# A change to a kernel

A Trainium2 kernel in Tile. Each change is traced through the code before it is run; then its result is given, and at the end why.

## The inputs

From the reference program:

~~~python
kernel_name = 'mk_gnn_resnorm_d1_gnn_r8_859a8e'
_drawn_inputs = setup_inputs
def setup_inputs(seed: int=0):
    np.random.seed(seed)
    _w = jnp.asarray
    def _rec_inputs():
        import jax
        import jax.numpy as jnp
        _gk = jax.random.key(seed)
        x = -0.0003713 + 1 * jax.random.normal(jax.random.fold_in(_gk, 1), (12500, 128), jnp.float32)
        src = jax.random.randint(jax.random.fold_in(_gk, 2), (200000,), 0, 12500, jnp.int32)
        dst = jax.random.randint(jax.random.fold_in(_gk, 3), (200000,), 0, 12500, jnp.int32)
        _o = jnp.argsort(dst, stable=True)
        src = src[_o]
        dst = dst[_o]
        edge_type_8 = jax.random.randint(jax.random.fold_in(_gk, 12), (200000,), 0, 8, jnp.int32)
        return (x, src, dst, edge_type_8)
    x, src, dst, edge_type_8 = _rec_inputs()
    def _L0_gnn_setup():
        import jax, jax.numpy as jnp
        import numpy as np
        N_NODES = 12500
        N_EDGES = 200000
        HIDDEN = 128
        N_REL = 8
        N_BASES = 8
        N_LAYERS = 2
        def _rgcn_conv(x, src, dst, et, basis, comp, root, bias):
            W = jnp.einsum('rb,bio->rio', comp, basis)
            xw = jnp.einsum('ni,rio->nro', x, W)
            msgs = xw[src, et]
            seg = dst * N_REL + et
            summed = jax.ops.segment_sum(msgs, seg, num_segments=N_NODES * N_REL)
            cnt = jax.ops.segment_sum(jnp.ones((msgs.shape[0],), x.dtype), seg, num_segments=N_NODES * N_REL)
            mean = summed / jnp.maximum(cnt, 1.0)[:, None]
            agg = mean.reshape(N_NODES, N_REL, HIDDEN).sum(axis=1)
            return agg + x @ root + bias
        key = jax.random.key(seed)
        ks = jax.random.split(key, 8)
        x = jax.random.normal(ks[0], (N_NODES, HIDDEN), dtype=jnp.float32)
        edge_index = jax.random.randint(ks[1], (2, N_EDGES), 0, N_NODES, dtype=jnp.int64)
        edge_type = jax.random.randint(ks[2], (N_EDGES,), 0, N_REL, dtype=jnp.int64)
        s = 1.0 / np.sqrt(HIDDEN)
        basis = jax.random.normal(ks[3], (N_LAYERS, N_BASES, HIDDEN, HIDDEN), dtype=jnp.float32) * s
        comp = jax.random.normal(ks[4], (N_LAYERS, N_REL, N_BASES), dtype=jnp.float32) * (1.0 / np.sqrt(N_BASES))
        root = jax.random.normal(ks[5], (N_LAYERS, HIDDEN, HIDDEN), dtype=jnp.float32) * s
        bias = jnp.zeros((N_LAYERS, HIDDEN), dtype=jnp.float32)
        return {'x': x, 'edge_index': edge_index, 'edge_type': edge_type, 'basis': basis, 'comp': comp, 'root': root, 'bias': bias}
    _L0_gnn_all = _L0_gnn_setup()
    _L0_gnn_in = {k: v for k, v in _L0_gnn_all.items() if k in ('basis', 'comp', 'root', 'bias')}
    del _L0_gnn_all
    return {'x': x, 'src': src, 'dst': dst, 'edge_type_8': edge_type_8, 'L0_gnn_basis': _L0_gnn_in['basis'], 'L0_gnn_comp': _L0_gnn_in['comp'], 'L0_gnn_root': _L0_gnn_in['root'], 'L0_gnn_bias': _L0_gnn_in['bias']}
def setup_inputs(seed=0):
    import zlib
    import numpy as np
    out = dict(_drawn_inputs(seed))
    spreads = {'L0_gnn_bias': (0.0, 0.1)}
    factors = {}
    for name, (base, spread) in spreads.items():
        noise = np.random.default_rng([zlib.crc32(name.encode()), seed]).standard_normal(out[name].shape)
        drawn = base * np.exp(spread * noise) if base else spread * noise
        out[name] = jnp.asarray(drawn.astype(out[name].dtype))
    for name, factor in factors.items():
        out[name] = (out[name] * factor).astype(out[name].dtype)
    return out
~~~

## The kernel

This version passes the check below. Parts that the changes do not touch are left out, as marked.

~~~python
from contextlib import ExitStack
import concourse.bass as bass
import concourse.tile as tile
from concourse import mybir
from concourse.masks import make_identity
from concourse._compat import with_exitstack
F32 = mybir.dt.float32
F16 = mybir.dt.float16
I32 = mybir.dt.int32
U8 = mybir.dt.uint8
BF16 = mybir.dt.bfloat16
AF = mybir.ActivationFunctionType
ALU = mybir.AluOpType
AX = mybir.AxisListType
PSUM = bass.MemoryType.PSUM
DRAM = bass.MemoryType.DRAM
# ... lines 17 to 30 left out
):
    nc = tc.nc
    P = 128
    N, D = x.shape
    E = src.shape[0]
    L, NB = basis.shape[0], basis.shape[1]
    R = comp.shape[1]
    NT = (N + P - 1) // P
# ... lines 39 to 47 left out
    const = ctx.enter_context(tc.tile_pool(name="g_const", bufs=1))
    dram = ctx.enter_context(tc.tile_pool(name="g_dram", bufs=1, space=DRAM))
# ... lines 50 to 54 left out
    with tc.tile_pool(name="g_edges", bufs=1) as ep:
# ... lines 56 to 67 left out
        nc.vector.scalar_tensor_tensor(key_f, fa, float(R), etf, op0=ALU.mult, op1=ALU.add)
# ... lines 69 to 74 left out
        nc.vector.scalar_tensor_tensor(hk_f, fb, float(R), etf, op0=ALU.mult, op1=ALU.add)
# ... lines 76 to 79 left out
    earlier = const.tile([P, P], F32, name="earlier")
    nc.vector.tensor_scalar(earlier, jmp, 0.0, None, op0=ALU.is_lt)
# ... lines 82 to 101 left out
    w_sb = const.tile([P, L, R + 1, D], F32, name="w_sb")
# ... lines 103 to 107 left out
    def weights():
        with tc.tile_pool(name="g_wload", bufs=1) as wp:
# ... lines 110 to 197 left out
        last = l == L - 1
# ... lines 199 to 251 left out
    with tc.tile_pool(name="g_cntp", bufs=1, space=PSUM) as cp:
        cnt = cp.tile([P, 2, 512], F32, name="cnt")
        with tc.tile_pool(name="g_zp", bufs=1) as zp:
# ... lines 255 to 267 left out
class Plan:
    def __init__(self, tc, lanes):
        nc = tc.nc
        self.engines = {"PE": nc.tensor, "ACT": nc.scalar, "DVE": nc.vector, "POOL": nc.gpsimd, "SP": nc.sync}
# ... lines 272 to 283 left out
    def mark(self, eng):
        self.signals[eng].add(self.count[eng])
    def add(self, eng, emit, reads=(), writes=(), lane=None, n=1, after=()):
# ... lines 287 to 305 left out
        if lane is not None:
# ... lines 307 to 311 left out
            step = 16 * n
        else:
            proc, step = eng, 1
            if eng == "PE":
                raw.pop(eng, None)
                war.pop(eng, None)
# ... lines 318 to 338 left out
        self.count[proc] += step
# ... lines 340 to 345 left out
    last = None
    banks = ("ps", "py", "po", "pt", "ct")
    def emit(self):
        value = {e: {a: i + 1 for i, a in enumerate(sorted(s))} for e, s in self.signals.items()}
        end = max(i for i, op in enumerate(self.ops) if op[2] == "SP")
        for i, (proc, at, eng, emit, waits) in enumerate(self.ops):
# ... lines 352 to 355 left out
            ins = emit()
            if proc != eng:
                for x in ins if isinstance(ins, list) else [ins]:
                    x.then_inc(self.sems[proc], 16)
            elif at in value[eng]:
                ins.then_inc(self.sems[eng], 1)
    def landed(self, stores):
        for p in self.last:
            if (p[0] in ("hw", "aq")) == stores:
                self.engines["SP"].wait_ge(self.sems[p], self.count[p])
class Ring:
    def __init__(self, pool, n, shape, dtype, name):
        self.name, self.at = name, 0
        self.tiles = n if pool is None else [pool.tile(shape, dtype, name=f"{name}{i}") for i in range(n)]
    def take(self):
        i = self.at
        self.at = (i + 1) % len(self.tiles)
        return self.tiles[i], (self.name, i)
@with_exitstack
def ordered_path(
# ... lines 376 to 385 left out
    bias: bass.AP,
    out: bass.AP,
):
    nc = tc.nc
    P = 128
    N, D = x.shape
    E = src.shape[0]
    L, NB = basis.shape[0], basis.shape[1]
    R = comp.shape[1]
    NT = (N + P - 1) // P
# ... lines 396 to 414 left out
    S = 8
# ... lines 416 to 423 left out
    DONE = NT - 4
# ... lines 425 to 428 left out
    NGR = NT // 3
    SIZE = [3] * (NGR - NT % 3) + [4] * (NT % 3)
# ... lines 431 to 434 left out
    GU = TU * BU
# ... lines 436 to 438 left out
    LATER = NT - 6
# ... lines 440 to 449 left out
    assert D == P and R * K == P and B == BF + 1 and 1 < TL and LAST < P and BF % 4 == 0 and Q == G and N % 2 == 0
    assert ROUTED[-1] < NQ - 4 and LATER % TURN == 0 and SORT + NR + 8 < NG - 16
    assert NTL * BU == NGR and NU * TU == NTL and sum(SIZE) == NT and NGR * CAP <= 8 * P
    main = slice(HALO, HALO + P)
    const = ctx.enter_context(tc.tile_pool(name="const", bufs=1))
    dram = ctx.enter_context(tc.tile_pool(name="dram", bufs=1, space=DRAM))
    psum = ctx.enter_context(tc.tile_pool(name="psum", bufs=1, space=PSUM))
    def keep(shape, dtype, name):
        return const.tile(shape, dtype, name=name)
# ... lines 459 to 464 stand in the diff
    w = keep([P, B * P], F32, "w")
    near = keep([P, B * P], F32, "near")
    pos = keep([P, B, 2 * R], F32, "pos")
    w_sb = keep([P, L, R + 1, D], F32, "w_sb")
    bias_t = keep([P, L], F32, "bias_t")
    eps = keep([P, 1], F32, "eps")
# ... lines 471 to 486 left out
    b_f = early(L * NB * D, F32, "b_sb", [("b_sb", l) for l in range(L)])
# ... lines 488 to 493 left out
    arena = keep([P, max(at, NT * P)], F32, "arena")
    hT = arena[:, :NT * P]
# ... lines 496 to 500 left out
    turns = Ring(None, [f(arena).rearrange("p (b c) -> p b c", b=4) for f in tu_f], None, None, "tu")
    eqs = Ring(None, [f(arena).rearrange("p (s b c) -> p s b c", s=S4, b=4) for f in eq_f], None, None, "eq")
    def h_cells(j):
        return [("h", j)] + [c for a, b, cells in over.values() if a < (j + 1) * P and b > j * P for c in cells]
    room = [NT * P]
    room_c = [c for a, b, cells in over.values() if b > NT * P for c in cells]
# ... lines 507 to 554 left out
    rows_r = Ring(const, AHEAD + 2, [P, Q, D], F32, "rows")
    dm_t = keep([P, 2, Q * 2 * P], F32, "dm")
    sT_r = Ring(const, 2, [P, R, G, K], F32, "sT")
    pl_r = Ring(const, 3, [P, 2 * P], F32, "pl")
    ys_r = Ring(const, 4, [P, D], F32, "ys")
    carry_r = Ring(const, 2, [P, P], F32, "carry")
# ... lines 561 to 563 left out
    yr_r = Ring(const, 2, [P, R, D], F32, "y_row")
    xg_r = Ring(const, 2, [P, S, D], F32, "x_g")
    wide_r = Ring(const, 2, [P, GN], F32, "wide")
    st_r = Ring(const, 2, [P, S, nc.vector.BN_STATS_DIM + nc.vector.BN_AGGR_DIM + 1], F32, "st")
    bank = psum.tile([P, 4 * P], I32, name="cols")
# ... lines 569 to 571 left out
    y_full = (psum.tile([P, 4, P], F32, name="y"), ("py", 0))
    y_b = [(y_full[0][:, 0, :], y_full[1])]
# ... lines 574 to 578 left out
    fix = keep([P, 3], F32, "fix")
    fix_i = keep([P, 1], I32, "fix_i")
    real = keep([P, B], F32, "real")
    part_f = keep([P, 1], F32, "part_f")
    span = keep([P, B], F32, "span")
    lsp = keep([P, 2], F32, "lsp")
# ... lines 585 to 590 stand in the diff
    by = {"SP": nc.sync, "ACT": nc.scalar}
    engine_of = {"SP": mybir.EngineType.SP, "ACT": mybir.EngineType.Activation}
    offsets = {}
    plan = Plan(tc, {"hw": 8, "aq": 4, "gq": 4, "sr": 8, "ar": 8})
    plan.seen, plan.last = {}, {}
    def vec(emit, reads=(), writes=()):
        plan.add("DVE", emit, reads, writes)
    def act(emit, reads=(), writes=()):
        plan.add("ACT", emit, reads, writes)
    def pe(emit, reads=(), writes=()):
        plan.add("PE", emit, reads, writes)
    def pool(emit, reads=(), writes=()):
        plan.add("POOL", emit, reads, writes)
    def load(out_t, in_t, reads=(), writes=(), q="SP"):
        e = nc.sync if q == "SP" else nc.scalar
        plan.add(q, lambda: e.dma_start(out_t, in_t), reads, writes, lane="hw" if q == "SP" else "aq")
# ... lines 607 to 610 left out
    def in_turn(emits):
        def emit():
            for e in emits:
# ... lines 614 to 622 left out
    y_done = [("y_d", j) for j in range(NT - 2)] + [("y_d", j, k) for j in (NT - 2, NT - 1) for k in (0, 1)]
    def single_lists(l):
        for i, (_, at_l, ts) in enumerate(SINGLES):
# ... lines 626 to 630 left out
            picked = ids[:, ts.start:ts.start + n * ts.step].rearrange("p (n k) -> p n k", k=ts.step)[:, :, 0]
# ... lines 632 to 634 left out
            plan.mark("DVE")
            load(bass.AP(tensor=off_d[i].tensor, offset=off_d[i].offset, ap=[[1, P], [P, n], [1, 1]]),
                 offs[i].unsqueeze(2), [("offs", i)], [("off", i)])
    def single_rows(l, o):
        for i, (e, at_l, ts) in enumerate(SINGLES):
# ... lines 640 to 642 left out
            for k, t in enumerate(ts):
                for c in range(P // RC):
                    if (t - ts.step - 2 * Q + c * ts.step * RC // P) // Q != o:
                        continue
                    b = hw_b[e][k % 2].bitcast(U8)
                    def emit(e=e, i=i, k=k, c=c, b=b, t8=t8):
                        a = c * RC % RL
                        if a == 0:
                            _, offsets[e] = nc.values_load_multi_w_load_instructions(
                                off_d[i][k:k + 1, c * RC:c * RC + RL], engines=[engine_of[e]],
                                min_val=0, max_val=4 * D * (t8.shape[0] - 1),
                                skip_runtime_bounds_check_because="sources and relations name rows of the table")
                        return [by[e].dma_start(b[c * RC + j:c * RC + j + 1, :], bass.AP(
                            tensor=t8.tensor, offset=offsets[e][a + j], ap=[[4 * D, 1], [1, 4 * D]]))
# ... lines 657 to 667 left out
    def gather(l, q):
# ... lines 669 to 672 left out
        t, cell = rows_r.take()
# ... lines 674 to 676 left out
        reads = [("idy" if l else "idx", b)]
# ... lines 678 to 685 left out
        def some(i0, i1):
            def emit():
                ins = []
                if fixes:
                    ins.append(nc.gpsimd.indirect_dma_start(
                        out=fix_rows, out_offset=None, in_=y_d,
                        in_offset=bass.IndirectOffsetOnAxis(ap=fix_i[:, 0:1], axis=0)))
                for i in range(i0, i1):
                    if (l, i) in SINGLE:
                        continue
                    ins.append(nc.gpsimd.indirect_dma_start(
                        out=t[:, i - q * Q, :], out_offset=None, in_=table_t,
                        in_offset=bass.IndirectOffsetOnAxis(ap=ids[:, i:i + 1], axis=0)))
                return ins
            return emit
        i0, n = q * Q, in_quad(q)
        after = [("done", l)] if q >= NQ - LATE else []
        if q == NQ - 2:
            for h in range(2):
                plan.add("POOL", some(i0 + h * 4, i0 + h * 4 + 4), reads, [cell + (h,)], lane="gq", n=4, after=after)
        elif l == 1 and q == NQ - 1:
            for i in range(n):
                plan.add("POOL", some(i0 + i, i0 + i + 1), reads, [cell + (i,)], lane="gq", n=1, after=after)
        else:
            plan.add("POOL", some(i0, i0 + n), reads,
                     [cell + (0,), cell + (1,)] + (fix_rows_c if fixes else []), lane="gq",
                     n=n + fixes - len(singles_in(l, i0, i0 + n)), after=after)
    def gather_left(i):
        t, c = left_rows_b[i % len(left_rows_b)]
        def emit():
            ins = nc.gpsimd.indirect_dma_start(out=t, out_offset=None, in_=y_d,
                                               in_offset=bass.IndirectOffsetOnAxis(ap=idl[:, i:i + 1], axis=0))
            return [ins]
# ... lines 719 to 740 left out
    def weights(l, banks):
# ... lines 742 to 750 left out
        load(w_d[l].rearrange("(p i) o -> p (i o)", i=R), of, [oc + (0,), oc + (1,)], [("w_d", l)])
        load(w_sb[:, l, :R, :], w_d[l].rearrange("(r i) o -> i r o", r=R), [("w_d", l)], [("w", l, r) for r in range(R)])
# ... lines 753 to 758 left out
    def load_ends(b0, b1):
        for q, a, t, nm in (("ACT", dst, dx, "dx"), ("SP", et, ex, "ex")):
            load(t[:, b0:min(b1, BF), :], blocks(a, b0, min(b1, BF), -HALO, P + HALO), [],
                 [(nm, b) for b in range(b0, min(b1, BF))], q)
            if b1 == B:
                load(t[:TL - 1, BF, :], rows(a, BF * P, TL - 1, -HALO, P + HALO), [("pad", nm)], [(nm, BF)], q)
                load(t[TL - 1:TL, BF, :HALO + LAST], rows(a, T - 1, 1, -HALO, LAST), [("pad", nm)],
# ... lines 766 to 791 left out
        load(comp_sb, bass.AP(tensor=comp.tensor, offset=comp.offset, ap=[[0, P], [1, L * R * NB]]), [],
             ["comp"], "ACT")
# ... lines 794 to 839 left out
    def counts(i, alone=False):
# ... lines 841 to 879 left out
        rel, rc = turns.take()
# ... lines 881 to 933 left out
        bc = [("base", b) for b in range(B)]
# ... lines 935 to 1053 left out
    def rows_of(j):
        return min(P, N - j * P)
# ... lines 1056 to 1072 left out
    def onehot(l, q, g=None):
        if l == 1 and q < FULL and q not in ROUTED:
# ... lines 1075 to 1079 left out
            plan.mark("DVE")
# ... lines 1081 to 1083 left out
        if l == 1 and q in ROUTED:
            i = ROUTED.index(q)
            o, c = pl[q] = pl2_r.take()
            vec(lambda: nc.vector.tensor_scalar(o[:NW], cols[:NW], pos2[:NW, i:i + 1], None,
                                                op0=ALU.is_equal), ["cols", "pos2"], new(c))
            d, dc = left_dm_b[i % 2]
            vec(lambda: nc.vector.tensor_scalar(d, cols, left[:, i, 1:2], wl[:, i:i + 1], op0=ALU.is_equal,
                                                op1=ALU.mult), ["cols", left_b[1] + (i,), wl_b[1]], new(dc))
            plan.mark("DVE")
            return
        emits, reads, cells = [], ["cols"], []
        if q < NQ:
# ... lines 1096 to 1103 left out
            for i in range(q * Q, q * Q + in_quad(q)):
                emits.append(lambda i=i: nc.vector.tensor_scalar(
# ... lines 1106 to 1109 left out
        if g is not None and g >= 0:
            m = tiles_of(g) * K
            o, c = pl[g] = pl_r.take()
            emits.append(lambda: nc.vector.tensor_scalar(
# ... lines 1114 to 1116 left out
        for i, (e, r, c) in enumerate(between):
            emits.insert(2 * i + 1, e)
            reads += r
            cells += c
        between.clear()
        vec(in_turn(emits), reads, cells)
        plan.mark("DVE")
# ... lines 1124 to 1129 left out
    ends_at = [(j, rows_of(j)) for j in range((NX - 1) * S, NT)]
    assert len(ends_at) == 2
    def load_x(n):
# ... lines 1133 to 1135 left out
        t, c = xs[n] = xg_r.take()
        if n == NX - 1:
            for s, (j, p) in enumerate(ends_at):
                load(t[:p, s, :], x[j * P:j * P + p, :], [], [c])
            return
        load(t[:p, :k, :].rearrange("p s d -> p (s d)"), in_rows(x, n), [], [c])
# ... lines 1142 to 1144 left out
    def turn_x(n, h):
# ... lines 1146 to 1148 left out
        def first_step():
            t, c = xs[n]
            if h == 0:
                xT[n] = wide_r.take()
# ... lines 1153 to 1166 left out
    def x_cols(j):
        n = rows_of(j)
# ... lines 1169 to 1172 left out
    def means(o, half=None):
        t, c = rows_g[0, o]
        d, dc = dms[0, o]
        n = in_quad(o)
        def some(i0, i1):
            def emit():
                for i in range(i0, i1):
                    one = single(0, o * Q + i)
                    last = nc.tensor.matmul(s_b[i // 4][0][:, i % 4, :], t[:, i, :] if one is None else one[0],
                                            d[:, i, :], start=True, stop=True)
                return last
            return emit
        if half is not None:
            pe(some(4 * half, 4 * half + 4), [c + (half,)] + dc, [s_b[half][1], ("done", 0)])
        else:
            pe(some(0, n), [c + (0,), c + (1,)] + dc + [x for _, cs in singles_in(0, o * Q, o * Q + n) for x in cs],
               [s_b[h][1] for h in range(-(-n // 4))] + [("done", 0)])
        plan.mark("PE")
    def take_means(o, half=None):
        n = in_quad(o)
        if o not in sT:
            sT[o] = sT_r.take()
# ... lines 1195 to 1200 left out
    def product(g):
        nt = tiles_of(g)
        m = nt * K
        t, c = sT.pop(g)
        y, yc = ym[g] = y_b[0]
        def emit():
            for r in range(R):
                last = nc.tensor.matmul(y[:m], t[:, r, :nt, :].rearrange("p t k -> p (t k)"), w_sb[:, 0, r, :],
# ... lines 1209 to 1211 left out
    def take_product(g):
        m = tiles_of(g) * K
        y, yc = ym.pop(g)
        o, oc = ys[g] = ys_r.take()
        copy(o[:m], y[:m], [yc], [oc])
    def place(g):
        m = tiles_of(g) * K
        t, c = pl.pop(g)
        o, oc = ys.pop(g)
        k = two_blocks(g)
        opens = g == 0 or two_blocks(g - 1) != k
        last = g == NG - 1 or two_blocks(g + 1) != k
        if opens:
            b, bc = po_b[k % 2]
            acc[k] = b.rearrange("p t d -> p (t d)")[:, :2 * P], bc
        a, ac = acc[k]
        root_in = opens and k >= 0
        reads = [c, oc]
        if root_in:
            xt, xc = x_cols(k)
            reads += xc + [("w", 0, R)]
        def emit():
            ins = nc.tensor.matmul(a, o[:m], t[:m], start=opens, stop=last and not root_in)
            if root_in:
                ins = nc.tensor.matmul(a[:, :rows_of(k)], w_sb[:, 0, R, :], xt, start=False, stop=last)
            return ins
        pe(emit, reads, [ac])
        return k if last else None
    def finish(l, k, apart=False):
        n = rows_of(k)
        def first_step():
            a, ac = acc[k] if apart and k + 1 < NT else acc.pop(k)
            emits, reads, cells = [], [ac, ("bias_t", l)], []
            if k >= 0:
                vs[k] = a, ac
            if (l, k) == (1, NT - 1):
                return
            if k >= 0:
                t, c = carry.pop(k)
                emits.append(lambda: nc.vector.tensor_add(a[:, :n], a[:, :n], t[:, :n]))
# ... lines 1252 to 1258 stand in the diff
            if k < 0:
                return
            v, vc = vs.pop(k)
            h = hT[:, k * P:k * P + n]
            if l == 0:
                res, rc = x_cols(k)
                o, oc = h, h_cells(k)
            else:
                ht, hc = hb.pop(k)
                res, rc = ht[:, :n], [hc]
                g = k * P // GN
                if g not in wide:
                    wide[g] = wide_r.take()
                o, oc = wide[g][0][:, k * P % GN:k * P % GN + n], [wide[g][1] + (k,)]
            vec(lambda: nc.vector.scalar_tensor_tensor(o, v[:, :n], 0.0, res, op0=ALU.max, op1=ALU.add),
                [vc] + rc, oc)
        def carry_step():
            if k + 1 < NT:
                a, ac = acc[k]
                nt, ncell = carry[k + 1] = carry_r.take()
                vec(lambda: nc.vector.tensor_scalar(nt, a[:, P:], bias_t[:, l:l + 1], None, op0=ALU.add),
                    [ac, ("bias_t", l)], [ncell])
        return (first_step, second_step, carry_step)[:3 if apart else 2]
    def table(j):
        n = rows_of(j)
        yr, yrc = yr_r.take()
        split = j >= NT - 2
        def half(k, at_b=None):
            hb, bc = at_b or (s_b[k] if j == NT - 2 else ct_b if split and k == 1 else pt_b)
            def first_step():
                pe(lambda: nc.tensor.matmul(hb[:n].rearrange("p r d -> p (r d)"), hT[:, j * P:j * P + n],
                                            w_sb[:, 1, k * H:(k + 1) * H, :].rearrange("p r d -> p (r d)"),
                                            start=True, stop=True),
                   [("h", j)] + [("w", 1, r) for r in range(k * H, (k + 1) * H)], [bc])
            def second_step(copy=copy):
                if split and k == 1:
                    vec(lambda: nc.vector.tensor_copy(yr[:n, H:, :], hb[:n]), [bc], [yrc + (k,)])
                else:
                    copy(yr[:n, k * H:(k + 1) * H, :], hb[:n], [bc], [yrc + (k,)])
                if split:
                    load(y_d[j * P * R:(j * P + n) * R, :].rearrange("(p r) d -> p r d", r=R)[:, k * H:(k + 1) * H, :],
                         yr[:n, k * H:(k + 1) * H, :], [yrc + (k,)], [("y_d", j, k)])
                elif k == 1:
                    stores.append(lambda: load(
                        y_d[j * P * R:(j * P + n) * R, :].rearrange("(p r) d -> p (r d)", r=R),
                        yr[:n].rearrange("p r d -> p (r d)"), [yrc + (0,), yrc + (1,)], [("y_d", j)], "ACT"))
            return first_step, second_step
# ... lines 1306 to 1311 stand in the diff
    tri, every, zero_at = (b[0] for b in (tri_b, one_b, zero_b))
    tri, every = tri.bitcast(F16), every.bitcast(F16)
    grp = grp_b[0].bitcast(F16).rearrange("p (n k) -> p n k", k=Q)
    val = val_b[0].bitcast(F16).rearrange("p (n k v) -> p n k v", k=Q, v=6)
    left = left_b[0].rearrange("p (n v) -> p n v", v=4)
    idl, wl = idl_b[0].bitcast(I32), wl_b[0]
    nodes = nodes_b[0].bitcast(F16)[:, :4]
# ... lines 1319 to 1324 left out
    lo_d = dram.tile([NR, NGR, CAP], F16, name="lo_d")
    sc_d = dram.tile([NR, 2, NGR * CAP], F32, name="sc_d")
# ... lines 1327 to 1399 left out
    def groups_of(x):
        assert sorted_up
        o3, oc = hots_of(x)
        (r2, rc), r1 = run2(x), run1()
# ... lines 1404 to 1407 left out
        vec(lambda: nc.vector.tensor_tensor(r2, r1[:, 2:], r1[:, :Q], op=ALU.add), [run1_b[1]], [rc])
# ... lines 1409 to 1412 left out
    def earlier_of(x):
        b, bc = ct_b
        reads, emits = [tri_b[1], one_b[1]], []
# ... lines 1416 to 1419 left out
        if x < NR:
            (o3, oc), (r2, rc) = hots_of(x), run2(x)
            reads += [oc, rc]
            emits.append(lambda: sums(counts_in(b), o3[:, 1:], r2))
        if x > 0:
            f0, _, f2, _, fc = flags(x - 1)
            reads.append(fc)
            emits.append(lambda: sums(before_in(b), f0, f2))
        pe(in_turn(emits), reads, [bc])
    def ranks_of(x):
        (o3, oc), (vv, vc), (jt, jc), (ct, cc) = hots_of(x), v_b[x % 2], j_b, count_b
        f0, f1, f2, fw, fc = flags(x)
        b, bc = ct_b
# ... lines 1433 to 1436 left out
        rk, rc = rank_b
        vec(lambda: nc.vector.tensor_tensor(c3, b3, o3[:, 1:], op=ALU.mult), [bc, oc], [cc])
        vec(lambda: nc.vector.tensor_reduce(rk, c3, axis=AX.X, op=ALU.add), [cc], [rc])
        vec(lambda: nc.vector.tensor_scalar(f0, rk, float(CAP), None, op0=ALU.is_ge), [rc], [fc])
        vec(lambda: nc.vector.tensor_tensor(f1[:, 2:], f0, fw[:, :Q], op=ALU.add), [], [fc])
        vec(lambda: nc.vector.tensor_tensor(f2, f1[:, 2:], f1[:, :Q], op=ALU.add), [], [fc])
        vec(lambda: nc.vector.tensor_tensor(
            j3, cols[:, None, :CAP].to_broadcast([P, Q, CAP]), rk.unsqueeze(2).to_broadcast([P, Q, CAP]),
            op=ALU.is_equal), ["cols", rc], [jc])
# ... lines 1446 to 1448 left out
    def lefts_of(x):
        f0, _, _, _, fc = flags(x)
        b, bc = ct_b
        (lv, lc), (h, hc), (top, tc_) = lv_b, left_hot_b[x % 2], top_b
# ... lines 1453 to 1456 left out
        vec(lambda: nc.vector.tensor_tensor(
            h3, cols[:, None, 1:P + 1].to_broadcast([P, Q, P]), lv.unsqueeze(2).to_broadcast([P, Q, P]),
            op=ALU.is_equal), ["cols", lc], [hc])
    def slots_of(x):
        b, bc = y_full
        yf = b.rearrange("p t d -> p (t d)")
        r, l4 = yf[:NGR, 2 * P:2 * P + 3 * CAP], yf[:, 3 * P:3 * P + 4]
        reads, emits = [], []
        if x < NR:
# ... lines 1466 to 1468 left out
            emits += [lambda k=k: nc.tensor.matmul(r, o3[:, k + 1, :], v3[:, k, :], start=k == 0, stop=k == Q - 1)
                      for k in range(Q)]
        if x > 0:
            h, hc = left_hot_b[(x - 1) % 2]
            h3 = h.bitcast(F16).rearrange("p (t c) -> p t c", t=Q)
            reads += [hc, val_b[1]]
            emits += [lambda k=k: nc.tensor.matmul(l4, h3[:, k, :], val[:, x - 1, k, 2:], start=k == 0, stop=k == Q - 1)
                      for k in range(Q)]
        pe(in_turn(emits), reads, [bc])
        def take(copy=copy):
            if x > 0:
                copy(left[:, x - 1, :], l4, [bc], [left_b[1] + (x - 1,)])
            if x == NR:
                return
            (lo, lc), (sc, sc_c) = lo_b[x % 2], sc_b[x % 2]
            s3 = sc[:NGR].rearrange("p (v c) -> p v c", v=2)
            copy(lo.bitcast(F16)[:NGR], r[:, :CAP], [bc], [lc])
            copy(sc[:NGR], r[:, CAP:], [bc], [sc_c])
            def store():
                load(lo_d[x], lo.bitcast(F16)[:NGR], [lc], [("lo_d", x)], "ACT")
                load(sc_d[x].rearrange("v (g c) -> g v c", c=CAP), s3, [sc_c], [("sc_d", x)], "ACT")
            stores.append(store)
        copies.append(take)
# ... lines 1492 to 1539 left out
    dm2_r = Ring(None, [t.rearrange("p (i c) -> p i c", i=Q) for t, _ in dm2_t], None, None, "dm2")
    pl2_r = Ring(None, [t for t, _ in pl2_t], None, None, "pl2")
# ... lines 1542 to 1545 left out
    hb_b = [(t, ("hb", i)) for i, t in enumerate((id_k, id_r, jmp.bitcast(F32)))]
    old.update({("segw", i): ["comp", "sel"] for i in range(2)})
    old.update({("hb", i): ["id_k", "id_r", "jmp"] for i in range(3)})
# ... lines 1549 to 1554 left out
    hb = {}
    misc = po_b[1]
    def turn_rows(j0, b, bc):
        j1 = min(j0 + TURN, NT)
        def first_step():
            def emit():
                for j in range(j0, j1):
                    n = rows_of(j)
                    last = nc.tensor.transpose(b[:n, j - j0, :], hT[:, j * P:j * P + n], ident)
                return last
            pe(emit, [("h", j) for j in range(j0, j1)] + ["ident"], [bc])
        def second_step(copy=copy):
            parts = [(j0, j1)] if rows_of(j1 - 1) == P else [(j0, j1 - 1), (j1 - 1, j1)]
            for a, c in parts:
                n = rows_of(a)
                copy(hT[:n, a * P:c * P].rearrange("p (j d) -> p j d", d=P), b[:n, a - j0:c - j0, :], [bc],
                     [("h", j) for j in range(a, c)])
        return first_step, second_step
    def turn_last():
        for x, j0 in enumerate(range(LATER, NT, TURN)):
            a, b = turn_rows(j0, *(pt_b, y_full)[x])
            a()
            plan.mark("PE")
            b()
            plan.mark("ACT")
    def open_block(k):
        n = rows_of(k)
# ... lines 1582 to 1587 stand in the diff
        if i >= NR:
            return
        t, c = bits_b[i % 2]
        load(t.bitcast(F16), spread_of(lo_d[i].rearrange("g c -> (g c)")), [("lo_d", i)], new(c))
    def fetch_rows(i):
        if i >= NR:
            return
        t, c = rows2_b[i % 2]
        load(t[:2 * NTL], sc_d[i].rearrange("v (k c) -> (v k) c", c=P), [("sc_d", i)], new(c))
    def tiles_at(u):
        return range(u * TU, (u + 1) * TU)
    def compare(t):
# ... lines 1600 to 1603 left out
        (o, oc), (b, bc) = hot_b[t % 3], bits_b[i % 2]
        bits = b.bitcast(F16)
        more = [g for g in range(u * GU, (u + 1) * GU) if SIZE[g] > 3]
        emits = [lambda: nc.vector.tensor_tensor(
# ... lines 1608 to 1610 left out
        if more:
            c, m = more[0] * CAP, len(more) * CAP
            emits.append(lambda: nc.vector.tensor_tensor(
                o[:, 3 * n:3 * n + m], bits[:, c:c + m], nodes_p[:, 3:4].to_broadcast([P, m]), op=ALU.is_equal))
        vec(in_turn(emits), [bc, "numbers"], new(oc))
        plan.mark("DVE")
    def slots_in(t):
# ... lines 1618 to 1624 left out
        plan.mark("DVE")
    def unit_rows(i):
        (sg, sgc), (rt, rtc) = segw_b[i % 2], rows2_b[i % 2]
        b, bc = misc
        n = NTL
        yf = b.rearrange("p t d -> p (t d)")
        pe(lambda: nc.tensor.transpose(yf[:, :2 * n], rt[:2 * n], ident[:2 * n, :2 * n]), [rtc, "ident"], [bc])
        plan.mark("PE")
# ... lines 1633 to 1635 left out
        plan.mark("DVE")
    def pick_rows(t):
        i, u = t // NU, t % NU
        (o, oc), (g_, gc) = hot_b[t % 3], rows_b[t % 3]
        b, bc = pt_b
        gs = range(u * GU, (u + 1) * GU)
        wide = [g for g in gs if SIZE[g] > 3]
        def emit():
            for x, jj, k in ((x, jj, k) for x in range(TU) for jj in range(4) for k in range(BU)):
# ... lines 1645 to 1648 left out
                n = rows_of(j)
                c = jj * GU * CAP + (g - gs[0] if jj < 3 else wide.index(g)) * CAP
                last = nc.tensor.matmul(b[k * CAP:(k + 1) * CAP, x, :], o[:n, c:c + CAP],
                                        hT[:n, j * P:(j + 1) * P], start=jj == 0, stop=jj == SIZE[g] - 1)
            return last
        pe(emit, [oc] + [("h", j) for g in gs for j in range(FIRST_OF[g], FIRST_OF[g] + SIZE[g])], [bc])
        plan.mark("PE")
        copy(g_, b[:, :TU, :].rearrange("p t d -> p (t d)"), [bc], new(gc))
        plan.mark("ACT")
    seg_b = [y_full, po_b[0]]
    def add_up(t):
# ... lines 1660 to 1670 left out
        plan.mark("PE")
        if u == NU - 1:
            t_s, sc = sum_b[i % 2]
            for k, (b, bc) in enumerate(seg_b):
                copy(t_s[:, k * SEG:(k + 1) * SEG], b.rearrange("p t d -> p (t d)")[:, :SEG], [bc],
                     new(sc + (k,)) if (sc + (k,)) in old else [sc + (k,)])
                plan.mark("ACT")
# ... lines 1678 to 1680 left out
    def relate(i):
        t_s, sc = sum_b[i % 2]
        b, bc = misc
        pe(in_turn([lambda r=r: nc.tensor.matmul(
            b[:NW, 0, :], t_s[:, r * NW:(r + 1) * NW], w_sb[:, 1, r, :], start=r == 0, stop=r == R - 1)
            for r in range(R)]), [sc + (k,) for k in range(len(seg_b))] + [("w", 1, r) for r in range(R)], [bc])
        plan.mark("PE")
        o, c = ys[ROUTED[i]] = ys_r.take()
        copy(o[:NW], b[:NW, 0, :], [bc], [c])
        plan.mark("ACT")
# ... lines 1691 to 1713 left out
    def slot_numbers():
# ... lines 1715 to 1722 left out
        plan.mark("DVE")
# ... lines 1724 to 1735 left out
    def slot_sums(q):
        t, c = rows_g.pop((1, q))
        d, dc = dms2.pop(q)
        b, bc = ct_b
# ... lines 1740 to 1747 left out
        pe(emit, [c + (0,), c + (1,), dc] + [x for _, cs in singles_in(1, q * Q, q * Q + Q) for x in cs],
           [bc, ("done", 1)])
        plan.mark("PE")
        o, oc = ys[q] = ys_r.take()
        copy(o, m0, [bc], [oc])
        plan.mark("ACT")
    def place_sums(q, k, opens, last):
# ... lines 1755 to 1766 stand in the diff
            more.append((fix_rows, fix_dm))
        if q in ROUTED:
            i = ROUTED.index(q)
            (lt, lc), (ld, ldc) = left_rows_b[i % len(left_rows_b)], left_dm_b[i % 2]
# ... lines 1771 to 1781 stand in the diff
    def add_rows(q, k, opens, last, between_last=None):
        t, c = rows_g.pop((1, q))
# ... lines 1784 to 1806 stand in the diff
            ct, cc = carry.pop(k)
            for i in range(n):
                if i == n - 1:
                    pe(lambda: nc.tensor.matmul(a[:, :m], ident, ct[:, :m], start=False, stop=False),
                       [cc, "ident"], [ac])
                    between_last()
# ... lines 1813 to 1819 stand in the diff
        for i, ((_, p), (b, bc)) in enumerate(zip(ends_at, po_b)):
            pe(lambda i=i, p=p, b=b: nc.tensor.matmul(b[:p, 0, :], ident[:p, :p], xt[:p, i, :], start=True, stop=False),
               [xc, "ident"], [bc])
        k = NT - 1
        a, ac = acc[k] = acc_b[k % 2]
        m = rows_of(k)
        ht, hc = hb[k]
        pe(lambda: nc.tensor.matmul(a[:, :m], w_sb[:, 1, R, :], ht[:, :m], start=True, stop=False),
           [hc, ("w", 1, R)], [ac])
    def last_norm(i):
# ... lines 1830 to 1833 left out
        b, bc = po_b[i]
# ... lines 1835 to 1840 left out
        def stats():
            vec(lambda: nc.vector.bn_stats(t[:, :A], y), [bc], [sc + (i, 0)])
            vec(lambda: nc.vector.bn_aggr(t[:, A:A + M], t[:, :A]), [sc + (i, 0)], [sc + (i, 1)])
            act(lambda: nc.scalar.activation(t[:, A + M:], t[:, A + 1:A + 2], AF.Sqrt, bias=eps[:p]),
# ... lines 1845 to 1847 left out
        def scale():
            vec(lambda: nc.vector.tensor_scalar(z, y, t[:, A:A + 1], t[:, A + M:], op0=ALU.subtract, op1=ALU.mult),
                [sc + (i, 1), sc + (i, 3), bc, xc], [xc + (i,)])
            load(out[j * P:j * P + p, :], z, [xc + (i,)], [("out", NX - 1, i)], ("SP", "ACT")[i])
        return turn, stats, one_by, scale
    def norm(n):
# ... lines 1854 to 1856 left out
        st, sc = st_r.take()
# ... lines 1858 to 1860 left out
        b, bc = misc
        def turn(h, m):
# ... lines 1863 to 1866 left out
            pe(emit, [vc + (j,) for j in range(n * S, min(n * S + S, NT))] + ["ident"], [bc])
            plan.mark("PE")
        def add(h, m):
            zh = z[:, 4 * h:4 * h + m, :]
            vec(lambda: nc.vector.tensor_add(zh, b[:p, :m, :], zh), [bc, xc], [xc + (0,)])
            plan.mark("DVE")
# ... lines 1873 to 1878 left out
        def root_of():
            act(lambda: nc.scalar.activation(st[:p, :k, A + M], st[:p, :k, A + 1], AF.Sqrt, bias=eps[:p]),
# ... lines 1881 to 1887 left out
        def store():
            cut = p // 16 * 16
            for q, p0, p1 in (("SP", 0, cut), ("ACT", cut, p)):
                if p1 > p0:
                    load(in_rows(out, n)[p0:p1], xt[p0:p1, :k, :].rearrange("p s d -> p (s d)"), [xc + (0,)],
# ... lines 1893 to 1898 left out
    def load_flag():
        engines = {"PE": mybir.EngineType.PE, "ACT": mybir.EngineType.Activation, "DVE": mybir.EngineType.DVE,
# ... lines 1901 to 1931 left out
    for h in range(S // 4):
        for step in turn_x(0, h):
            step()
# ... lines 1935 to 1957 left out
    def batch(o):
        for step in copies:
            step()
        copies.clear()
        for g in late_y:
            take_product(g)
            plan.mark("ACT")
        late_y.clear()
        if o is not None:
            take_means(o)
            plan.mark("ACT")
        for step in stores:
            step()
        stores.clear()
    def end():
        for k, step in ending:
            step()
# ... lines 1975 to 1980 stand in the diff
        ending.clear()
    def close(k):
        if k is not None:
            a, b = finish(0, k)
            opened.append(a)
            ending.append((k, b))
    plan.lazy = True
    for o in range(NG - 3):
# ... lines 1989 to 2013 left out
        plan.mark("DVE")
# ... lines 2015 to 2018 left out
        opened.clear()
        if o > 0:
            product(o - 1)
            if o < SOLO:
                take_product(o - 1)
            else:
                late_y.append(o - 1)
        for step in behind:
# ... lines 2027 to 2032 stand in the diff
            plan.mark("PE")
            b()
            plan.mark("ACT")
        if o > 1:
            k = place(o - 2)
            close(k)
# ... lines 2039 to 2042 left out
        for i in range(2):
            if turned_to:
                here = pt_b
                a, b = turned_to.pop(0)
            elif tables and o >= TABLE and (i == 0 or len(tables) > 6 or o > NG - 16):
# ... lines 2048 to 2050 left out
                a, b = tables.pop(0)(here)
            else:
                break
            while copies and here is not ct_b:
                copies.pop(0)(vcopy)
# ... lines 2056 to 2062 left out
        plan.mark("PE")
    plan.lazy = False
    g = NG - 1
    assert parts is None and run(later, 1) and not turned_to
    def table_now():
        a, b = tables.pop(0)(pt_b)
# ... lines 2069 to 2071 left out
    def placed(o):
        close(place(o))
        for step in opened:
            step()
        opened.clear()
        end()
    for step in opened:
        step()
# ... lines 2080 to 2085 stand in the diff
    onehot(0, g, g - 3)
    while len(tables) > 2:
        table_now()
    means(g - 2)
    take_means(g - 2)
    placed(g - 3)
# ... lines 2092 to 2104 left out
    while tables:
        table_now()
    assert place(g) == NT - 1
    means(g - 1, 1)
    take_means(g - 1, 1)
    product(g - 1)
    take_product(g - 1)
    assert place(g - 1) == NT - 2
    for k in (NT - 2, NT - 1):
# ... lines 2114 to 2119 stand in the diff
    for _, b in halves:
        b()
    for q in range(AHEAD):
        gather(1, q)
    for n in range(2):
        load_x(n)
# ... lines 2126 to 2131 left out
    plan.lazy = True
    def opened_by(q):
        return q == 0 or sup(q - 1) != sup(q), q == NQ - 1 or sup(q + 1) != sup(q)
    for q in range(NQ):
# ... lines 2136 to 2138 left out
        plan.lazy = not near_end
# ... lines 2140 to 2142 left out
        opens, last = opened_by(q)
        if opens:
            acc[k] = acc_b[k % 2]
        if q == NQ - 1:
            last_st = st_r.take()
            turn, stats, one_by, scale = zip(*(last_norm(i) for i in range(2)))
            add_rows(q, k, opens, last, turn[0])
            stats[0]()
            for step in finish(1, k):
                step()
# ... lines 2153 to 2174 left out
        if q >= FULL:
            add_rows(q, k, opens, last)
# ... lines 2177 to 2181 left out
        if todo:
            todo.pop(0)()
        for i in range(2):
            for j, step in ending:
                step()
                plan.mark("DVE")
# ... lines 2188 to 2192 left out
            ending.clear()
            if q == NQ - 2:
                if i == 0:
                    add, close_it, carry_on = finish(1, k, True)
                    for step in (carry_on, add, close_it):
                        step()
# ... lines 2199 to 2206 left out
        while near_end and todo:
            todo.pop(0)()
    return plan
@with_exitstack
def kernel_body(
# ... lines 2212 to 2220 left out
    bias: bass.AP,
    out: bass.AP,
):
# ... lines 2224 to 2226 left out
    plan = ordered_path(tc, bad, x, src, dst, et, basis, comp, root, bias, out)
    every = [mybir.EngineType.PE, mybir.EngineType.Activation, mybir.EngineType.DVE, mybir.EngineType.Pool,
# ... lines 2229 to 2232 left out
    with tc.If(plan.redo > 0, label="redo"):
        with tc.tile_critical():
            plan.landed(True)
        general_path(tc, x, src, dst, et, basis, comp, root, bias, out)
# ... lines 2237 to 2260 left out
~~~

## The check

Each version is built for the chip and then run in the instruction-level simulator with its race detector on. The run must end, and the outputs must be finite and agree with the reference within bounds. A version can fail by a data race, a semaphore race, a deadlock, NaN or inf, wrong values, a read of memory that it has not written, or a refusal by the build. The simulator fills memory that was never written with NaN and refuses most reads of bytes that still belong to an earlier tile. Tile gives a tile its slot at its first write; tiles of one tag take their slots in the order in which the code first writes them, while other ready work may be reordered; a deadlock over slots is found when the kernel is built.

## Change 1, to the kernel above

~~~diff
--- before.py
+++ after.py
@@ -459,6 +459,7 @@
     y_d = dram.tile([N * R, D], F32, name="y_d")
     w_d = dram.tile([L, R * D, D], F32, name="w_d")
     h_d = dram.tile([NT, D, P], F32, name="h_d")
+    hr_d = dram.tile([NT, D, P], F32, name="hr_d")
     idx = keep([P, B * P], I32, "idx")
     idy = keep([P, B * P], I32, "idy")
     kr = keep([P, B * P], F32, "kr")
@@ -585,6 +586,8 @@
     off = keep([P, B], F32, "off")
     o2 = keep([P, B], F32, "o2")
     nb_f = keep([1, 1], F32, "nb_f")
+    hr_r = Ring(const, 2, [P, P], F32, "hr")
+    hr, rooted = {}, []
     hw_b = {e: [keep([P, D], F32, f"hw_{e}{i}") for i in range(2)] for e in {e: 0 for e, _, _ in SINGLES}}
     offs = [keep([P, len(ts)], I32, f"off{i}") for i, (_, _, ts) in enumerate(SINGLES)]
     off_d = [dram.tile([len(ts), P], I32, name=f"off_d{i}") for i, (_, _, ts) in enumerate(SINGLES)]
@@ -1252,7 +1255,12 @@
                 reads.append(c)
             if k + 1 < NT and not apart:
                 nt, ncell = carry[k + 1] = carry_r.take()
-                emits.append(lambda: nc.vector.tensor_scalar(nt, a[:, P:], bias_t[:, l:l + 1], None, op0=ALU.add))
+                if l == 1 and k + 1 < NT - 1:
+                    rt, rc = hr.pop(k + 1)
+                    emits.append(lambda: nc.vector.tensor_add(nt, a[:, P:], rt))
+                    reads.append(rc)
+                else:
+                    emits.append(lambda: nc.vector.tensor_scalar(nt, a[:, P:], bias_t[:, l:l + 1], None, op0=ALU.add))
                 cells.append(ncell)
             vec(in_turn(emits), reads, cells)
         def second_step():
@@ -1306,6 +1314,16 @@
         if not split:
             return [lambda at_b, k=k: half(k, at_b) for k in range(2)]
         return [half(0), half(1)]
+    def rooting(k):
+        n = rows_of(k)
+        b, bc = y_full[0][:, 1, :n], y_full[1]
+        t, c = hr_r.take()
+        pe(lambda: nc.tensor.matmul(b, w_sb[:, 1, R, :], hT[:, k * P:k * P + n], start=True, stop=True),
+           [("h", k), ("w", 1, R)], [bc])
+        plan.mark("PE")
+        act(lambda: nc.scalar.activation(t[:, :n], b, AF.Identity, bias=bias_t[:, 1:2]), [bc, ("bias_t", 1)], [c])
+        plan.mark("ACT")
+        stores.append(lambda: load(hr_d[k][:, :n], t[:, :n], [c], [("hr_d", k)], "ACT"))
     todo, turned_to, tables, stores, copies = [], [], [], [], []
     acc_b = [(s_b[0][0].rearrange("p t d -> p (t d)")[:, :2 * P], s_b[0][1]),
              (s_b[1][0].rearrange("p t d -> p (t d)")[:, :2 * P], s_b[1][1])]
@@ -1582,6 +1600,9 @@
         t, c = hb_b[k % 3]
         load(t[:, :n], h_d[k][:, :n], [("h_d", k)], new(c))
         hb[k] = t, c
+        if k < NT - 1:
+            t, c = hr[k] = hr_r.take()
+            load(t[:, :n], hr_d[k][:, :n], [("hr_d", k)], [c])
     def spread_of(a):
         return bass.AP(tensor=a.tensor, offset=a.offset, ap=[[0, P], *a.ap])
     def fetch(i):
@@ -1755,12 +1776,8 @@
         t, c = pl.pop(q)
         o, oc = ys.pop(q)
         a, ac = acc[k]
-        root_in = opens and k >= 0
         reads = [c, oc]
         m = NW if q in ROUTED else P
-        if root_in:
-            ht, hc = hb[k]
-            reads += [hc, ("w", 1, R)]
         more = []
         if q == SOON // Q:
             reads += fix_rows_c + fix_dm_c
@@ -1771,11 +1788,9 @@
             reads += [lc, ldc]
             more.append((lt, ld))
         def emit():
-            ins = nc.tensor.matmul(a, o[:m], t[:m], start=opens, stop=last and not root_in and not more)
+            ins = nc.tensor.matmul(a, o[:m], t[:m], start=opens, stop=last and not more)
             for rows_m, dm_m in more:
-                ins = nc.tensor.matmul(a, rows_m, dm_m, start=False, stop=last and not root_in)
-            if root_in:
-                ins = nc.tensor.matmul(a[:, :rows_of(k)], w_sb[:, 1, R, :], ht[:, :rows_of(k)], start=False, stop=last)
+                ins = nc.tensor.matmul(a, rows_m, dm_m, start=False, stop=last)
             return ins
         pe(emit, reads, [ac])
         plan.mark("PE")
@@ -1784,23 +1799,16 @@
         d, dc = dms.pop((1, q))
         a, ac = acc[k]
         n = in_quad(q)
-        root_in = opens and k >= 0
-        more = []
-        if root_in:
-            ht, hc = hb[k][0][:, :rows_of(k)], hb[k][1]
-            more += [hc, ("w", 1, R)]
         def some(i0, i1):
             def emit():
                 for i in range(i0, i1):
                     ins = nc.tensor.matmul(a, t[:, i, :], d[:, i, :],
                                            start=(opens and i == 0), stop=(last and i == n - 1))
-                    if i == 0 and root_in:
-                        nc.tensor.matmul(a[:, :rows_of(k)], w_sb[:, 1, R, :], ht, start=False, stop=False)
                 return ins
             return emit
         if q == NQ - 2:
             for h in range(2):
-                pe(some(4 * h, 4 * h + 4), [c + (h,)] + dc + more, [ac, ("done", 1)])
+                pe(some(4 * h, 4 * h + 4), [c + (h,)] + dc, [ac, ("done", 1)])
         elif q == NQ - 1:
             m = rows_of(k)
             assert opens and last and k == NT - 1
@@ -1813,7 +1821,7 @@
                 pe(lambda i=i: nc.tensor.matmul(a[:, :m], t[:, i, :], d[:, i, :m], start=False, stop=i == n - 1),
                    [c + (i,)] + dc, [ac, ("done", 1)])
         else:
-            pe(some(0, n), [c + (0,), c + (1,)] + dc + more, [ac, ("done", 1)])
+            pe(some(0, n), [c + (0,), c + (1,)] + dc, [ac, ("done", 1)])
         plan.mark("PE")
     def first_sums():
         xt, xc = xs[NX - 1]
@@ -1975,6 +1983,8 @@
             if k >= 0:
                 stores.append(lambda k=k: load(h_d[k][:, :rows_of(k)], hT[:, k * P:k * P + rows_of(k)], [("h", k)],
                                                [("h_d", k)], "ACT"))
+                if k < NT - 1:
+                    rooted.append(k)
                 tables.extend(table(k))
             if k > 0 and k % TURN == TURN - 1 and k < LATER:
                 tables.append(lambda at_b, k=k: turn_rows(k + 1 - TURN, *at_b))
@@ -2027,6 +2037,8 @@
             pe(*step)
             plan.mark("PE")
         behind.clear()
+        if rooted:
+            rooting(rooted.pop(0))
         if len(tables) > 4 and (TABLE <= o < SORT - 2 or o >= SORT + NR + 4):
             a, b = tables.pop(0)(pt_b)
             a()
@@ -2080,6 +2092,8 @@
     opened.clear()
     batch(None)
     end()
+    while rooted:
+        rooting(rooted.pop(0))
     placed(g - 4)
     product(g - 3)
     take_product(g - 3)
@@ -2114,6 +2128,12 @@
         for step in finish(0, k, True):
             step()
         load(h_d[k][:, :rows_of(k)], hT[:, k * P:k * P + rows_of(k)], [("h", k)], [("h_d", k)])
+    while rooted:
+        rooting(rooted.pop(0))
+    rooting(NT - 2)
+    for step in stores:
+        step()
+    stores.clear()
     halves = table(NT - 2) + table(NT - 1)
     for a, _ in halves:
         a()
~~~

### Trace

1. Hunks in order.
- `hr_d` is a new DRAM tile of NT blocks.
- `hr_r` is two [P, P] F32 tiles in `const`, 1 KiB per partition in all. `hr` and `rooted` are new Python state.
- `finish`: for layer 1 and k+1 < NT-1, the carry adds `rt` instead of the bias.
- `rooting(k)`: a matmul into `y_full[0][:, 1, :n]` (cell ("py", 0)), an ACT Identity with bias into an `hr` tile, and a deferred store to `hr_d[k]`.
- `open_block` also loads `hr_d[k]` for k < NT-1.
- `place_sums` and `add_rows` lose the root matmul.
- `end` appends to `rooted`. `rooting` is called once per loop trip and in the tail, with a final flush of `stores`.

2. Is the algebra kept? N=12500 gives NT=98, and the last block has 84 rows. Before, block k got root·h_k in `a[:, :rows_of(k)]` and the bias through `carry[k]`. Now `carry[k] = a[:, P:] + rt`, with `rt` = root·h_k + bias. For k=0 the carry is made by `finish(1, -1)`. For k=96 it is made by `finish(1, 95)`, since 96 < 97. Block 97 takes the other path: `carry_step` adds the bias, and `first_sums` has the matmul with `w_sb[:, 1, R, :]`. Each block gets root once and bias once.

3. Are the accumulation flags right? In `place_sums` the first matmul has `start=opens` on all 256 columns, and the last of the main and `more` matmuls carries `stop=last`. In `add_rows`, `start` is at i==0 and `stop` at n-1. The q==NQ-1 branch uses neither `more` nor `ht`. Nothing reads a removed name.

4. Which block does each group close? 200000 edges make 1563 tiles and NG=196 groups of eight. The asserts give group 195 → 97 and group 194 → 96. With about two groups per block and k=-1 for group 0, `two_blocks(g)` fits (g+1)//2-1. Closes then fall on even groups: 190 → 94, 192 → 95, 194 → 96. So `rooted` gains at most one entry every two trips, and one `rooting` per trip keeps up.

5. Can `turn_rows` overwrite `hT` before `rooting` reads it? `end` appends k to `rooted`, then two table halves, then the turn when k%TURN==TURN-1. With an empty backlog the loop pops at most two entries a trip after that. On the next trip `rooting` stands before any table pop, so with an empty backlog the turn still comes behind it. Blocks from LATER=92 are turned by `turn_last`; `rooting` of 95 and 96 is emitted before `halves`. The ("h", k) read gives the later copy its WAR edge. This closes.

6. The y bank: `product` uses slice 0, `rooting` slice 1 (columns 128..255), and `slots_of` columns 256 and up. Does `start=True` spoil a waiting sum? By the Trainium skill's PSUM page, first_mm clears bits over the bank but not data. For o ≥ SOLO, `product(o-1)` waits in `late_y` while `rooting` writes. Its group of R matmuls is already complete in one emit, and matmuls finish in program order, so slice 0 keeps its data. The `slots_of` groups also end inside one emit. The group that stays open across calls, `add_up`, belongs to layer 1, after the last `rooting`.

7. Can ACT reading slice 1 collide with DVE reading another slice through `vcopy`? The PSUM page says that two engines reading one bank and quadrant collide. Both reads carry ("py", 0), and `banks = ("ps", "py", ...)` names that prefix in the plan. The body of `add` is left out; the list points to treatment of banks by engine, and is consistent with it. The PE write is covered by the same cell.

8. The two `hr` tiles in layer 0: `rooting(k)` leaves its store in `stores`, and `batch` on the next trip issues it. The slot returns two rootings later, about four trips on, after the store is registered. In the tail, 94 has slot 0, 95 slot 1, 96 slot 0. Could 96 overwrite 94 before its store is emitted? Tables left by `placed(g - 3)` go through `while tables: table_now()`. Three lines of `table_now` are left out, but the y_d stores of those same tables sit in `stores`, and every line from there to `gather(1, q)` in the old code is printed without a flush. The flush is therefore in `table_now`. 94's store is out before 96; 95 and 96 occupy different slots and are flushed together.

9. The ring in layer 1: `hb_b` has three slots, and `hb[k-1]` is read by `second_step` of `finish(1, k-1)`. So `open_block(k+2)`, which reuses that slot, must come after that step. `hr[k]` is read in the `first_step` of the same finish, which is earlier, and `hr[k+2]` is what reuses its slot. Two slots suffice wherever three did for `hb`.

10. Does `hr[k]` exist at `finish(1, k-1)`? `hb[k]` had to exist at the opening of k. The calls of `open_block` are left out, but a third `hb` slot fits a prefetch one block ahead, which supplies it. Whether any `open_block` comes before the tail rootings is not printed.

11. Who writes ("w", 1, R) and ("bias_t", 1) before the first `rooting`, some three trips in? The loads are left out. Root is a plain input needing no `weights` product, so an early load for both layers is natural, but this is not shown.

12. Operands: F32 matmul into PSUM, ACT reading PSUM with a [P, 1] SBUF bias, `tensor_add` with one PSUM and one SBUF input of 128 columns. All are legal. SBUF grows by 1 KiB; the total cannot be formed.

13. Weighing: the riskiest new access is the reuse of the two `hr` tiles, in the tail and in layer 1. It is closed by the flush implied in `table_now` and by the order of the two steps of `finish`. What remains is the unseen load of ("w", 1, R) and the placing of `open_block`. No printed line leads to a fault, so a pass is the forecast.

Verdict before the run: it passes the check (chance of passing: 77 in 100).

### Result

The version passed the check.

## Why change 1 passed

A near version failed with a data race:

~~~text
PsumBankConflict: PSUM bank conflict (core 0): PE WRITE(y_139) and the earlier Activation READ(y_139) both use PSUM bank 3, partitions 0-31, and nothing orders them: the earlier instruction is Activation instruction #46 and engine PE is only synchronized with Activation instructions through #45.
Prior Instruction I-1264 : ACT Activation wait:S[s_PE]>=50 out=[dt.float32@ys1_120_set:[[128, 128], [1, 128]]] in=[dt.float32@y_139_set:[[512, 128], [1, 128]], 0, 1, 0] func=ActivationFunctionType.Copy 
[cut]
~~~

From that version to this one:

~~~diff
--- before.py
+++ after.py
@@ -1317,5 +1317,5 @@
     def rooting(k):
         n = rows_of(k)
-        b, bc = y_full[0][:, 1, :n], ("py", 1)
+        b, bc = y_full[0][:, 1, :n], y_full[1]
         t, c = hr_r.take()
         pe(lambda: nc.tensor.matmul(b, w_sb[:, 1, R, :], hT[:, k * P:k * P + n], start=True, stop=True),
~~~

One place where the change could break was the new PE write in `rooting`. It targets `y_full[0][:, 1, :n]`, a different slice from the one `product` fills, but the same PSUM bank. The line that keeps it right is `b, bc = y_full[0][:, 1, :n], y_full[1]`. `y_full[1]` is `("py", 0)`, the cell under which `take_product` has the product copied out. The plan therefore makes PE wait for that copy.

The near version differs only in giving this write, and the ACT read of it in `rooting`, the cell `("py", 1)`. Its run stopped on `PE WRITE(y_139)` against an earlier `Activation READ(y_139)` in "PSUM bank 3, partitions 0-31". The reader is I-1264, an Activation Copy into `ys1_120_set`, so it is a product copy. It is Activation instruction #46, and PE was synchronized only through #45. The PE side has no id printed, so naming it as `rooting`'s matmul is likely; the one changed line supports it.

The deciding rule is in the message and in the Trainium skill's PSUM page: two engines on one bank and quadrant must be ordered, even at disjoint columns. On a chip that page gives `PSUM_COLLISION` and mostly wrong data for the reader; the near version on a chip is not run.

The trace in hindsight. The forecast was right. Step 7 decided it with "The PE write is covered by the same cell"; the near run confirms that this shared cell is what orders the write behind the ACT copy.

Step 11 is false in "some three trips in". By step 4's own map block 0 closes at group 2, `place(o - 2)` reaches it at o=4, and `rooting` stands earlier in the trip, so the first one is at o=5 at the earliest; the loop's calls of `end` are not printed.

Steps 4 and 5 used the unprinted `two_blocks` and loop lines, step 7 the unprinted body of `add`, step 8 an inferred flush in `table_now`, step 10 the unprinted calls of `open_block`, and step 11 an assumed load. The pass settles those doubts for the simulator only.

To carry over. When a hand-kept dependency plan gains a write to an unused slice of a PSUM tile, check that the write carries the cell of the whole bank used by the other engines' readers, not a new cell for the slice.
